# A change to a kernel

A Trainium2 kernel in Tile for eight cores. Each change is traced through the code before it is run; then its result is given, and at the end why.

## The reference

~~~python
import numpy as np
import jax
import jax.numpy as jnp
def _softmax(x, axis=-1):
    return jax.nn.softmax(x, axis=axis)
def _gelu(x):
    return jax.nn.gelu(x, approximate=True)
def _silu(x):
    return jax.nn.silu(x)
def _sigmoid(x):
    return jax.nn.sigmoid(x)
def _layernorm(x, axis=-1, eps=1e-05):
    m = jnp.mean(x, axis=axis, keepdims=True)
    v = jnp.var(x, axis=axis, keepdims=True)
    return (x - m) / jnp.sqrt(v + eps)
def _scatter_add(tgt, idx, src, axis=0):
    return tgt.at[idx].add(src)
def _segment_sum(src, seg, n):
    return jax.ops.segment_sum(src, seg, n)
kernel_name = 'mk_rec_standalone_d1_rec_r8_5ce131'
def setup_float32(seed: int=0):
    np.random.seed(seed)
    _w = jnp.asarray
    def _rec_inputs():
        import jax
        import jax.numpy as jnp
        _rk = jax.random.key(0)
        r_inputs = -0.00171016 + 1.00035 * jax.random.normal(jax.random.fold_in(_rk, 1), (512, 40, 32), jnp.float32)
        return r_inputs
    r_inputs = _rec_inputs()
    def _L0_rec_setup():
        import jax, jax.numpy as jnp
        import numpy as np
        B, F0, K = (256, 40, 32)
        CIN_SIZE = [200, 200]
        def _cin(inputs, params):
            Bb, F0_, Kk = inputs.shape
            res = inputs
            outs = []
            for wq, wk, wv, cw in params:
                x0_wk = inputs * wk
                x0_wv = inputs * wv
                xi_wq = res * wq
                phi = jnp.einsum('bfk,bgk->bkfg', x0_wk, xi_wq)
                alpha = jax.nn.softmax(phi, axis=2)
                x = alpha * jnp.transpose(x0_wv, (0, 2, 1))[:, :, :, None]
                x = x.reshape(Bb, Kk, -1)
                out = jnp.einsum('bkc,cj->bjk', x, cw[0])
                outs.append(out)
                res = out
            cat = jnp.concatenate(outs, axis=1)
            return cat.sum(axis=-1)
        key = jax.random.key(0)
        ks = jax.random.split(key, 1 + 4 * len(CIN_SIZE))
        field_num = [F0] + CIN_SIZE
        d = {'inputs': jax.random.normal(ks[0], (B, F0, K), dtype=jnp.float32)}
        for i in range(len(CIN_SIZE)):
            d[f'wq{i}'] = jax.random.normal(ks[1 + 4 * i], (1, field_num[i], K), dtype=jnp.float32) * 0.05
            d[f'wk{i}'] = jax.random.normal(ks[2 + 4 * i], (1, F0, K), dtype=jnp.float32) * 0.05
            d[f'wv{i}'] = jax.random.normal(ks[3 + 4 * i], (1, F0, K), dtype=jnp.float32) * 0.05
            lim = (6.0 / (F0 * field_num[i] + field_num[i + 1])) ** 0.5
            d[f'cw{i}'] = jax.random.uniform(ks[4 + 4 * i], (1, F0 * field_num[i], field_num[i + 1]), minval=-lim, maxval=lim, dtype=jnp.float32)
        return d
    _L0_rec_all = _L0_rec_setup()
    _L0_rec_in = {k: v for k, v in _L0_rec_all.items() if k in ('wq0', 'wk0', 'wv0', 'cw0', 'wq1', 'wk1', 'wv1', 'cw1')}
    del _L0_rec_all
    return {'r_inputs': r_inputs, 'L0_rec_wq0': _L0_rec_in['wq0'], 'L0_rec_wk0': _L0_rec_in['wk0'], 'L0_rec_wv0': _L0_rec_in['wv0'], 'L0_rec_cw0': _L0_rec_in['cw0'], 'L0_rec_wq1': _L0_rec_in['wq1'], 'L0_rec_wk1': _L0_rec_in['wk1'], 'L0_rec_wv1': _L0_rec_in['wv1'], 'L0_rec_cw1': _L0_rec_in['cw1']}
def reference_float32(r_inputs, L0_rec_wq0, L0_rec_wk0, L0_rec_wv0, L0_rec_cw0, L0_rec_wq1, L0_rec_wk1, L0_rec_wv1, L0_rec_cw1):
    import jax
    import jax.numpy as jnp
    def _L0_rec_ref(inputs, wq0, wk0, wv0, cw0, wq1, wk1, wv1, cw1):
        import jax, jax.numpy as jnp
        import numpy as np
        B, F0, K = (256, 40, 32)
        CIN_SIZE = [200, 200]
        def _cin(inputs, params):
            Bb, F0_, Kk = inputs.shape
            res = inputs
            outs = []
            for wq, wk, wv, cw in params:
                x0_wk = inputs * wk
                x0_wv = inputs * wv
                xi_wq = res * wq
                phi = jnp.einsum('bfk,bgk->bkfg', x0_wk, xi_wq)
                alpha = jax.nn.softmax(phi, axis=2)
                x = alpha * jnp.transpose(x0_wv, (0, 2, 1))[:, :, :, None]
                x = x.reshape(Bb, Kk, -1)
                out = jnp.einsum('bkc,cj->bjk', x, cw[0])
                outs.append(out)
                res = out
            cat = jnp.concatenate(outs, axis=1)
            return cat.sum(axis=-1)
        return _cin(inputs, [(wq0, wk0, wv0, cw0), (wq1, wk1, wv1, cw1)])
    y = _L0_rec_ref(r_inputs, L0_rec_wq0, L0_rec_wk0, L0_rec_wv0, L0_rec_cw0, L0_rec_wq1, L0_rec_wk1, L0_rec_wv1, L0_rec_cw1)
    return y
_drawn_inputs = setup_float32
def setup_float32(seed=0):
    import zlib
    import numpy as np
    out = dict(_drawn_inputs(seed))
    spreads = {}
    factors = {'L0_rec_wq0': 8.0, 'L0_rec_wk0': 8.0, 'L0_rec_wq1': 64.0, 'L0_rec_wk1': 64.0}
    for name, (base, spread) in spreads.items():
        noise = np.random.default_rng([zlib.crc32(name.encode()), seed]).standard_normal(out[name].shape)
        drawn = base * np.exp(spread * noise) if base else spread * noise
        out[name] = jnp.asarray(drawn.astype(out[name].dtype))
    for name, factor in factors.items():
        out[name] = (out[name] * factor).astype(out[name].dtype)
    return out
def setup_inputs():
    return {k: jnp.asarray(v).astype(jnp.bfloat16) for k, v in setup_float32(0).items()}
def reference(**inputs):
    out = reference_float32(**{k: v.astype(jnp.float32) for k, v in inputs.items()})
    return jax.tree.map(lambda v: v.astype(jnp.bfloat16), out)
~~~

## The kernel

This version passes the check below. Parts that the changes do not touch are left out, as marked.

~~~python
import numpy as np
import concourse.bass as bass
import concourse.tile as tile
from concourse import mybir
BF = mybir.dt.bfloat16
F32 = mybir.dt.float32
AF = mybir.ActivationFunctionType
OP = mybir.AluOpType
AX = mybir.AxisListType
def input_shard_spec():
    return {"r_inputs": (("core_a", "core_b", "hbm"), None, None)}
def _consts():
    p = np.arange(128)
    kk = np.arange(16)
    c32 = np.arange(32)
    c16 = np.arange(16)
    cols = {}
    cols["I"] = np.eye(128)
    cols["mkk"] = np.repeat((p[:, None] % 16 == kk[None, :]), 10, axis=1)
    cols["mk16"] = (p[:, None] % 16 == kk[None, :])
    cols["m8"] = (np.arange(40)[None, :] % 8 == p[:, None] // 16)
    cols["SA"] = (p[:, None] % 32 == p[None, :] % 32)
# ... lines 23 to 49 left out
def kernel(tc, ins, outs):
# ... lines 51 to 53 left out
    V, S, T, G = nc.vector, nc.scalar, nc.tensor, nc.gpsimd
    Q = nc.sync
# ... lines 56 to 59 left out
    ftab_d = nc.inline_tensor(ftab, name="ftab")
    def v(t, off, *dims, p0=0, pn=None):
        base = t[:]
        ps, pc = base.ap[0]
        pn = pc - p0 if pn is None else pn
        return bass.AP(base.tensor, base.offset + p0 * ps + off, [[ps, pn]] + [list(q) for q in dims])
    def d(t, off, *dims):
        base = t[:]
        return bass.AP(base.tensor, base.offset + off, [list(q) for q in dims])
    with contextlib.ExitStack() as es:
        P = lambda name, bufs, **kw: es.enter_context(tc.tile_pool(name=name, bufs=bufs, **kw))
        cp = P("cp", 1)
        hp = P("hp", 2)
        qp = P("qp", 2)
        ep = P("ep", 1)
# ... lines 75 to 78 left out
        def bankA():
            return pa.tile([128, 512], F32, name="pa")
        def bankB():
            return pb.tile([128, 512], F32, name="pb")
        def bankL2():
            return big.tile([128, 2, 512], F32, name="big")
        def bankL():
            t = big.tile([128, 2, 512], F32, name="big")
            return t[:, 0, :]
        S.preload_act_table_set("natural_log_exp_and_others")
        ct = cp.tile([128, ctab.shape[1]], BF, name="ct")
        ft = cp.tile([128, ftab.shape[1]], F32, name="ft")
        xn = cp.tile([80, 32, 32], BF, name="xn")
        wn = cp.tile([80, 5, 32], BF, name="wn")
        wqn = cp.tile([100, 2, 32], BF, name="wqn")
        NC1 = cn["SA"][0]
        NC2 = cn["Q0"][0]
        def C(n, p0=0, pn=128):
            o, w = cn[n]
            return ct[p0:p0 + pn, o:o + w]
        def CB(n, *dims):
            a = C(n)
            return bass.AP(a.tensor, a.offset, [list(a.ap[0])] + [list(q) for q in dims])
        def F(n, j=0, w=1):
            o, _ = fn[n]
            return ft[:, o + j:o + j + w]
        Q.dma_start(out=xn[:, 0:8, :], in_=d(x, 0, [32, 80], [2560, 8], [1, 32]))
        S.dma_start(out=wn[0:40, 0, :], in_=ins["L0_rec_wk0"][0, :, :])
        Q.dma_start(out=ct[:, 0:NC1], in_=ctab_d[:, 0:NC1])
        S.dma_start(out=wn[0:40, 1, :], in_=ins["L0_rec_wq0"][0, :, :])
        Q.dma_start(out=wn[0:40, 2, :], in_=ins["L0_rec_wv0"][0, :, :])
        S.dma_start(out=ft[:], in_=ftab_d[:])
        Q.dma_start(out=wn[40:80, 2, :], in_=ins["L0_rec_wv0"][0, :, :])
        S.dma_start(out=wn[0:40, 3, :], in_=ins["L0_rec_wk1"][0, :, :])
        Q.dma_start(out=ct[:, NC1:NC2], in_=ctab_d[:, NC1:NC2])
        S.dma_start(out=wqn[:], in_=d(ins["L0_rec_wq1"], 0, [32, 100], [3200, 2], [1, 32]))
        S.dma_start(out=wn[0:40, 4, :], in_=ins["L0_rec_wv1"][0, :, :])
        cw0a = cp.tile([128, 10, 200], BF, name="cw0a")
        cw0b = cp.tile([128, 3, 200], BF, name="cw0b")
        cw1a = cp.tile([128, 50, 200], BF, name="cw1a")
        cw1b = cp.tile([80, 20, 200], BF, name="cw1b")
        vsel = [cp.tile([128, 8, 192], BF, name=f"vsel{i}") for i in range(2)]
        dB = cp.tile([128, 32 * 160], BF, name="dB")
        qn = cp.tile([128, 32, 40], BF, name="qn")
        qbb = cp.tile([128, 32, 4, 8], BF, name="qbb")
        mine = cp.tile([128, 400], BF, name="mine")
        C0 = (0, 3, 6, 7)
        cw0 = ins["L0_rec_cw0"]
        cw1 = ins["L0_rec_cw1"]
        G.memset(cw0b[96:128, :, :], 0.0)
        for t in vsel:
            G.memset(t[:], 0.0)
        G.memset(mine[:], 0.0)
        Bd = dp.tile([8, 40, 200], BF, name="Bd")
        Vd = dp.tile([4, 4, 40, 128], BF, name="Vd")
        Wd = dp.tile([4, 4, 4, 4, 384], BF, name="Wd")
        Qd = [dp.tile([8, 128, 200], BF, name=f"Qd{h}") for h in range(4)]
        Rd = [dp.tile([128, 200], BF, name=f"Rd{q}") for q in range(16)]
        Xd = [dp.tile([16, 64, 200], BF, name=f"Xd{h}") for h in range(4)]
        def cwload(gate):
            G.tensor_copy(cw0a[:, 0, 0:1], gate)
            G.tensor_copy(ct[:, NC2:NC2 + 1], gate)
            G.tensor_copy(xn[:, 8, 0:1], gate[0:80])
            Q.dma_start(out=xn[:, 8:32, :], in_=d(x, 16 * 1280, [32, 80], [2560, 24], [1, 32]))
            for fj in range(4):
                G.dma_start(out=v(cw0a, 0, [200, 10], [1, 200], p0=32 * fj, pn=32),
                            in_=d(cw0, fj * 80000, [200, 32], [8000, 10], [1, 200]))
            G.dma_start(out=d(Bd, 0, [200, 40], [8000, 8], [1, 200]), in_=d(cw0, 6400, [8000, 40], [200, 8], [1, 200]))
            for c in range(4):
                o, n = (0, 600) if c < 3 else (400, 200)
                G.dma_start(out=v(cw0b, o, [1, n], p0=32 * c, pn=32),
                            in_=d(Bd, C0[c] * 200 + o, [2000, 4], [8000, 8], [1, n]))
            Q.dma_start(out=ct[:, NC2:], in_=ctab_d[:, NC2:])
        wt = {}
        def weights(l):
            wd = hp.tile([40, 2, 2, 8, 16], BF, name="wd", bufs=1)
            V.tensor_copy(v(wd, 0, [128, 4], [16, 8], [1, 16]), v(wn, l * 96, [16, 4], [0, 8], [1, 16], pn=40))
            yield
            ws = bankB()
            for i in range(4):
                kh, b2 = divmod(i, 2)
                T.matmul(ws[32 * i:32 * i + 32, 0:40], lhsT=v(wd, kh * 128, [1, 32]),
                         rhs=C("I", 0, 40)[:, 0:40], start=True, stop=True, skip_group_check=True)
            for kh in range(2):
                T.matmul(ws[:, 40 + kh * 40:80 + kh * 40], lhsT=v(wd, (2 + kh) * 128, [1, 128]),
                         rhs=C("I", 0, 40)[:, 0:40], start=True, stop=True, skip_group_check=True)
            yield
            if l == 0:
                wt["wks"] = cp.tile([128, 2, 40], F32, name="wks")
                wt["wq0s"] = cp.tile([128, 2, 2, 40], BF, name="wq0s")
            else:
                wt["wv1m"] = cp.tile([128, 2, 2, 2, 40], BF, name="wv1m")
            V.tensor_scalar(wt["wks"][:, l, :], ws[:, 0:40], F("sgn"), None, OP.mult)
            if l == 0:
                V.tensor_scalar(wt["wq0s"][:], v(ws, 40, [40, 2], [0, 2], [1, 40]), F("sgn"), None, OP.mult)
            else:
                for g in range(2):
                    V.tensor_tensor(wt["wv1m"][:, g], v(ws, 40, [40, 2], [0, 2], [1, 40]),
                                    CB("m8", [0, 2], [0, 2], [1, 40]), OP.mult)
        def weights1():
            wqd = hp.tile([100, 2, 2, 16, 8], BF, name="wqd", tag="qq", bufs=2)
            V.tensor_copy(v(wqd, 0, [128, 4], [8, 16], [1, 8]), v(wqn, 0, [16, 4], [1, 16], [0, 8]))
            yield
            wqp = bankB()
            for gh in range(2):
                for kh in range(2):
                    T.matmul(wqp[:, kh * 200 + gh * 100:kh * 200 + gh * 100 + 100], lhsT=v(wqd, (gh * 2 + kh) * 128, [1, 128]),
                             rhs=C("I", 0, 100)[:, 0:100], start=True, stop=True)
            yield
            wq1r = cp.tile([128, 400], BF, name="wq1r")
            V.tensor_copy(wq1r[:], wqp[:, 0:400])
            wt["wq1r"] = wq1r
        def run(g):
            for _ in g:
                pass
        st = {}
        hi = tc.high_priority
        def vload(h0, n):
            for h in range(h0, h0 + n):
                vn = hp.tile([80, 2, 16, 8], BF, name="vn")
                V.tensor_tensor(v(vn, 0, [128, 2], [1, 8], [8, 16]), v(xn, h * 256, [16, 2], [32, 8], [1, 16]),
                                v(wn, 64, [16, 2], [0, 8], [1, 16]), OP.mult)
                Q.dma_start(out=d(Vd, h * 20480, [128, 80], [10240, 2], [1, 128]), in_=vn[:])
            for c in range(4):
                Q.dma_start(out=d(Wd, c * 24576 + h0 * 1536, [384, n * 4], [6144, 4], [1, 384]),
                            in_=d(Vd, h0 * 20480 + C0[c] * 128, [5120, n * 4], [1280, 4], [1, 384]))
        def vread(h):
            vxa = hp.tile([128, 4, 10, 128], BF, name="vxa", bufs=1)
            for i in range(4):
                Q.dma_start(out=v(vxa, i * 1280, [1, 1280]), in_=d(Vd, h * 20480 + i * 5120, [1280, 4], [0, 32], [1, 1280]))
            vxb = hp.tile([128, 4, 384], BF, name="vxb", bufs=1)
            Q.dma_start(out=v(vxb, 0, [1, 1536]), in_=d(Wd, h * 1536, [6144, 16], [0, 8], [1, 1536]))
            st["vx", h] = vxa, vxb
        def preheat(n):
            L = bankL2()
            for u in range(n):
                T.matmul(L[:, u % 2, 0:400], lhsT=C("I"), rhs=ct[:, 0:400], start=True, stop=True, skip_group_check=True)
        def prep(h, steady=False):
            first, second = h == 0, h == 1
            xd = hp.tile([80, 8, 2, 8, 16], BF, name="xd", tag="xd", bufs=1)
            with hi():
                V.tensor_copy(v(xd, 0, [128, 16], [16, 8], [1, 16]), v(xn, h * 256, [16, 16], [0, 8], [1, 16]))
            yield 1
            xi = bankB() if steady else bankA()
            for g in range(8):
                for i in range(4):
                    kh, b2 = divmod(i, 2)
                    T.matmul(xi[32 * i:32 * i + 32, g * 40:g * 40 + 40], lhsT=v(xd, (g * 2 + kh) * 128, [1, 32]),
                             rhs=C("I", 0, 80)[:, b2 * 40:b2 * 40 + 40], start=True, stop=True, skip_group_check=True)
            xr = hp.tile([128, 32, 40], BF, name="xr", bufs=4)
            q0 = hp.tile([128, 32, 40], BF, name="q0", bufs=1)
            a0s = hp.tile([128, 8, 40], BF, name="a0s", bufs=1)
            a1d = hp.tile([128, 8, 40, 2], BF, name="a1d", bufs=4)
            def amake(l):
                tmp = hp.tile([128, 8, 40], F32, name="atmp", bufs=1)
                V.tensor_tensor(tmp[:], v(xi, 0, [40, 8], [1, 40]), v(wt["wks"], l * 40, [0, 8], [1, 40]), OP.mult)
                mx = hp.tile([128, 8], F32, name="amx", bufs=2)
                V.tensor_reduce(mx[:], tmp[:], AX.X, OP.max)
                if l == 0:
                    V.tensor_tensor(a0s[:], tmp[:], v(mx, 0, [1, 8], [0, 40]), OP.subtract)
                else:
                    V.tensor_tensor(a1d[:], v(tmp, 0, [40, 8], [1, 40], [0, 2]), v(mx, 0, [1, 8], [0, 40], [0, 2]), OP.subtract)
            def rep(u):
                L = big.tile([128, 2, 512], F32, name="big")
                for w in range(16):
                    g, i = divmod(u * 16 + w, 4)
                    kh, b2 = divmod(i, 2)
                    T.matmul(L[:, w // 8, w % 8 * 40:w % 8 * 40 + 40], lhsT=v(xd, (g * 2 + kh) * 128, [1, 128]),
                             rhs=C("I", 0, 80)[:, b2 * 40:b2 * 40 + 40], start=True, stop=True, skip_group_check=True)
                S.copy(v(xr, u * 640, [320, 2], [1, 320]), v(L, 0, [512, 2], [1, 320]))
            def qmake(u):
                V.tensor_tensor(v(q0, u * 640, [160, 4], [1, 160]), v(xr, u * 640, [160, 4], [1, 160]),
                                v(wt["wq0s"], 0, [0, 4], [1, 160]), OP.mult)
            def qpos():
                V.tensor_scalar(v(qn, 0, [1, 1280]), v(q0, 0, [1, 1280]), 0.0, None, OP.max)
                for fj in range(4):
                    V.tensor_scalar(v(qbb, fj * 8, [32, 32], [1, 8]), v(q0, 32, [40, 32], [1, 8]),
                                    F("mfj", fj), 0.0, OP.mult, OP.max)
            if first:
                rep(0)
                w0 = weights(0)
                next(w0)
                next(w0)
                rep(1)
                run(w0)
                amake(0)
                yield
                qmake(0)
                qmake(1)
            elif second:
# ... lines 269 to 273 left out
                qmake(1)
                qpos()
            else:
                amake(0)
                amake(1)
                for u in range(2):
                    rep(u)
                    qmake(u)
                qpos()
                yield 0
                yield 0
            if first:
                preheat(4)
            else:
                yield 1
            ab = bankB()
            for i in range(4):
                for fj in range(4):
                    T.matmul(ab[32 * fj:32 * fj + 32, i * 80:i * 80 + 80], lhsT=C("I")[:, 32 * i:32 * i + 32],
                             rhs=v(a0s, fj * 10, [40, 8], [1, 10]), start=True, stop=True, skip_group_check=True)
            aB = hp.tile([128, 8, 4, 10], BF, name="aB", bufs=1)
            with hi():
                V.tensor_copy(v(aB, 0, [10, 4], [40, 8], [1, 10]), v(ab, 0, [80, 4], [10, 8], [1, 10]))
            st["xr", h], st["a1d", h] = xr, a1d
            st["e0", h] = (ep.tile([128, 4, 10, 128], BF, name="e0a", bufs=2), ep.tile([128, 4, 3, 128], BF, name="e0b", bufs=2))
            for hh in range(2):
                V.tensor_tensor(v(dB, hh * 2560, [160, 16], [10, 16], [1, 10]), v(aB, hh * 160, [10, 16], [0, 16], [1, 10]),
                                CB("mkk", [0, 16], [10, 16], [1, 10]), OP.mult)
                if first and hh == 0:
                    qpos()
            if first:
                preheat(8)
            yield 0
            if first or second:
                amake(1)
            st["p", h] = True
        def l0unit(h, hh, u):
            e0a, e0b = st["e0", h]
            L = big.tile([128, 2, 512], F32, name="big")
            if u < 4:
                i = u
                for j in range(2):
                    for w in range(2):
                        blk = (hh * 4 + j * 2 + w) * 4 + i
                        for fj in range(4):
                            T.matmul(v(L, j * 512 + w, [32, 10], [2, 16], p0=32 * fj, pn=32),
                                     lhsT=v(qn, blk * 40, [1, 32], p0=32 * fj, pn=32),
                                     rhs=v(dB, blk * 160, [1, 10], [10, 16], p0=32 * fj, pn=32),
                                     start=True, stop=True, skip_group_check=True)
                S.activation(v(e0a, i * 1280 + hh * 4, [2, 2], [8, 160], [1, 2]), v(L, 0, [512, 2], [2, 160], [1, 2]), AF.Exp)
            else:
                for i in range(4):
                    for g in range(4):
                        blk = (hh * 4 + g) * 4 + i
                        for c in range(4):
                            T.matmul(v(L, i * 256 + g, [64, 3], [4, 16], p0=32 * c, pn=32), lhsT=v(qbb, blk * 32, [1, 32]),
                                     rhs=v(dB, blk * 160 + C0[c], [1, 3], [10, 16]), start=True, stop=True, skip_group_check=True)
                S.activation(v(e0b, hh * 4, [384, 4], [8, 48], [1, 4]), v(L, 0, [256, 4], [4, 48], [1, 4]), AF.Exp)
        def l0rest(h, first=False):
            e0a, e0b = st["e0", h]
            vxa, vxb = st["vx", h]
            r0 = hp.tile([128, 2, 512], BF, name="r0", bufs=1)
            def norm(i):
                V.tensor_tensor(e0a[:, i], e0a[:, i], v(r0, i * 128, [0, 10], [1, 128]), OP.mult)
                V.tensor_tensor(e0a[:, i], e0a[:, i], vxa[:, i], OP.mult)
            def normb():
                V.tensor_tensor(e0b[:], e0b[:], v(r0, 512, [128, 4], [0, 3], [1, 128]), OP.mult)
                V.tensor_tensor(e0b[:], e0b[:], v(vxb, 0, [384, 4], [1, 384]), OP.mult)
            def inv(sp, o, n):
                S.activation(v(sp, 0, [1, n]), v(sp, 0, [1, n]), AF.Ln)
                S.activation(v(r0, o, [1, n]), v(sp, 0, [1, n]), AF.Exp, scale=-1.0)
            def sumb(sp):
                for f in range(3):
                    T.matmul(v(sp, 0, [1, 512]), lhsT=C("SC" if f < 2 else "SB"), rhs=v(e0b, f * 128, [384, 4], [1, 128]),
                             start=(f == 0), stop=(f == 2), skip_group_check=True)
            o0 = hp.tile([128, 4, 200], BF, name="o0", bufs=1)
            qs = hp.tile([128, 4, 2, 200], BF, name="qs", bufs=1)
            Os = {}
            def contract(n0, n1):
                for nn in range(n0, n1):
                    i, n = divmod(nn, 13)
                    i2, w = divmod(i, 2)
                    if n == 0 and w == 0 and not first:
                        Os[i2] = bankB()
                    O = Os[i2]
                    l, r = (e0a[:, i, n, :], cw0a[:, n, :]) if n < 10 else (e0b[:, i, n - 10, :], cw0b[:, n - 10, :])
                    T.matmul(v(O, w * 200, [1, 200]), lhsT=l, rhs=r, start=(n == 0), stop=(n == 12), skip_group_check=True)
                    if n == 12 and w == 1:
                        qq = hp.tile([128, 2, 200], BF, name="qq", bufs=2)
                        with hi():
                            V.tensor_copy(o0[:, 2 * i2:2 * i2 + 2, :], v(O, 0, [200, 2], [1, 200]))
                            V.tensor_tensor(qq[:], o0[:, 2 * i2:2 * i2 + 2, :], v(wq1r, i2 * 200, [0, 2], [1, 200]), OP.mult)
                        if h < 2:
                            Os["q", i2] = qq
                            continue
                        with hi():
                            V.tensor_scalar(v(qs, i2 * 800, [400, 2], [1, 200]), qq[:], 0.0, None, OP.max)
                            V.tensor_scalar(v(qs, i2 * 800 + 200, [400, 2], [1, 200]), qq[:], -1.0, 0.0, OP.mult, OP.max)
                        Q.dma_start(out=d(Qd[h], i2 * 102400, [200, 128], [25600, 4], [1, 200]), in_=v(qs, i2 * 800, [200, 4], [1, 200]))
                        Q.dma_start(out=v(q1, 0, [1, 1600], p0=64 * i2, pn=64), in_=d(Qd[h], i2 * 102400, [1600, 64], [1, 1600]))
            def qsel(gp):
                L = bankL2()
                for g4 in range(4):
                    for i in range(4):
                        T.matmul(L[32 * i:32 * i + 32, g4 // 2, g4 % 2 * 200:g4 % 2 * 200 + 200], lhsT=C(f"Q{gp * 4 + g4}"),
                                 rhs=Os["q", i // 2][:, i % 2, :], start=True, stop=True, skip_group_check=True)
                S.activation(v(q1, gp * 800, [400, 2], [1, 400]), v(L, 0, [512, 2], [1, 400]), AF.Relu)
            st["q1", h] = q1 = hp.tile([128, 8, 200], BF, name="q1")
            if first:
                us = [(h, hh, u) for hh, u in ((0, 0), (0, 1), (0, 4), (1, 4), (1, 0), (1, 1), (0, 2), (1, 2), (0, 3), (1, 3))]
                for u in us[:3]:
                    l0unit(*u)
                w1, w2 = weights1(), weights(1)
                next(w2)
                next(w1)
                next(w2)
                l0unit(*us[3])
                run(w2)
                yield
                next(w1)
                l0unit(*us[4])
                run(w1)
                wq1r = wt["wq1r"]
                l0unit(*us[5])
                sp = bankA()
                sumb(sp)
                inv(sp, 512, 512)
                normb()
                for i in range(4):
                    sp = (bankB, bankA)[i % 2]()
                    for f in range(10):
                        T.matmul(sp[:, 0:128], lhsT=C("SA"), rhs=e0a[:, i, f, :], start=(f == 0), stop=(f == 9))
                    inv(sp, i * 128, 128)
                    norm(i)
                    yield
                    if i == 2:
                        OL = bankL2()
                        Os[0], Os[1] = OL[:, 0, :], OL[:, 1, :]
                        contract(0, 13)
                    for u in us[6 + 2 * i:8 + 2 * i]:
                        l0unit(*u)
                contract(13, 26)
                yield
                contract(26, 52)
                qsel(0)
                yield
                qsel(1)
                yield
            else:
                wq1r = wt["wq1r"]
                sp = bankB()
                for f in range(10):
                    T.matmul(sp[:], lhsT=C("SA"), rhs=v(e0a, f * 128, [1280, 4], [1, 128]), start=(f == 0), stop=(f == 9))
                    if f in (2, 5):
                        yield 1
                yield 0
                inv(sp, 0, 512)
                norm(0)
                yield 1
                sp = bankB()
                sumb(sp)
                yield 0
                inv(sp, 512, 512)
                normb()
                norm(1)
                yield 0
                norm(2)
                yield 1
                contract(0, 9)
                yield 1
                contract(9, 18)
                norm(3)
                yield 1
                contract(18, 26)
                yield 0
                yield 1
                contract(26, 35)
                yield 1
                contract(35, 44)
                yield 1
                contract(44, 52)
                yield 0
                if h < 2:
                    yield 1
                    qsel(0)
                    qsel(1)
                st["r", h] = True
                yield 0
                yield 0
                yield 1
            pp = bankB()
            for i in range(4):
                T.matmul(pp[32 * h:32 * h + 16, 0:200], lhsT=C(f"sb{i % 2}"), rhs=o0[:, i, :], start=(i == 0), stop=(i == 3))
            with hi():
                V.tensor_copy(mine[32 * h:32 * h + 16, 0:200], pp[32 * h:32 * h + 16, 0:200])
        def l1pre(q):
            h, ql = divmod(q, 4)
            a1d, xr = st["a1d", h], st["xr", h]
            d1 = qp.tile([128, 2, 40, 16], BF, name="d1")
            G.tensor_tensor(v(d1, 0, [16, 80], [2, 8], [1, 2]), v(a1d, ql * 160, [2, 80], [0, 8], [1, 2]),
                            CB("mk16", [0, 80], [2, 8], [1, 2]), OP.mult)
            st["d1", q] = d1
            st["e1", q] = ep.tile([128, 2, 4, 5, 200], BF, name="e1", bufs=3)
        def l1pair(q, n, gs=None):
            h, ql = divmod(q, 4)
            q1, d1, e1 = st["q1", h], st["d1", q], st["e1", q]
            def lmm(o, g, i, f5):
                T.matmul(o, lhsT=v(d1, g * 640 + f5 * 128, [1, 128], p0=32 * i, pn=32),
                         rhs=v(q1, (ql * 2 + g) * 200, [1, 200], p0=32 * i, pn=32), start=True, stop=True, skip_group_check=True)
            Ls = [bankL2() for _ in range(2)]
            for f in range(2 if gs is None else 1):
                for i in range(4):
                    g, f5 = (n // 2, n % 2 * 2 + f) if n < 4 else (f if gs is None else gs, 4)
                    lmm(Ls[i // 2][:, i % 2, f * 200:f * 200 + 200], g, i, f5)
            for j in range(2):
                if n < 4:
                    S.activation(v(e1, n // 2 * 4000 + j * 2000 + n % 2 * 400, [1000, 2], [1, 400]),
                                 v(Ls[j], 0, [512, 2], [1, 400]), AF.Exp)
                elif gs is None:
                    S.activation(v(e1, j * 2000 + 800, [1000, 2], [4000, 2], [1, 200]),
                                 v(Ls[j], 0, [512, 2], [200, 2], [1, 200]), AF.Exp)
# ... lines 495 to 497 left out
        def tailS(g):
            e1 = st["e1", 15]
            sp = (bankA, bankL)[g]()
            for f5 in range(5):
                for b2 in range(2):
                    for t in (2 * g, 2 * g + 1):
                        T.matmul(sp[32 * t:32 * t + 32, 0:200], lhsT=C(f"dK{b2}"),
                                 rhs=v(e1, (t * 2 + b2) * 1000 + f5 * 200, [1, 200]),
                                 start=(f5 == 0 and b2 == 0), stop=(f5 == 4 and b2 == 1), skip_group_check=True)
            st["tsp", g] = sp
        def tailR(g):
            sp = st["tsp", g]
            S.activation(sp[64 * g:64 * g + 64, 0:200], sp[64 * g:64 * g + 64, 0:200], AF.Ln)
            if g == 0:
                st["tr1"] = qp.tile([128, 200], BF, name="r1")
                st["trr"] = qp.tile([128, 8, 200], BF, name="rr")
            r1, rr = st["tr1"], st["trr"]
            S.activation(r1[64 * g:64 * g + 64, :], sp[64 * g:64 * g + 64, 0:200], AF.Exp, scale=-1.0)
            L = bankL2()
# ... lines 517 to 520 left out
        def tailN(g):
            e1, rr = st["e1", 15], st["trr"]
            for t in (2 * g, 2 * g + 1):
                V.tensor_tensor(v(e1, t * 2000, [1000, 2], [200, 5], [1, 200]), v(e1, t * 2000, [1000, 2], [200, 5], [1, 200]),
                                v(rr, t * 400, [200, 2], [0, 5], [1, 200]), OP.mult)
        def tailK(g):
# ... lines 527 to 539 left out
            xs = qp.tile([128, 2, 200], BF, name="xs")
# ... lines 541 to 546 left out
        def l1S(q, part):
            e1 = st["e1", q]
            if part == 0:
                st["sp", q] = pa.tile([128, 512], F32, name="pa")
            sp = st["sp", q]
            for f5 in (range(4) if part == 0 else (4,)):
                for b2 in range(2):
                    for t in range(4):
                        T.matmul(sp[32 * t:32 * t + 32, 0:200], lhsT=C(f"dK{b2}"),
                                 rhs=v(e1, (t * 2 + b2) * 1000 + f5 * 200, [1, 200]),
                                 start=(f5 == 0 and b2 == 0), stop=(f5 == 4 and b2 == 1), skip_group_check=True)
        def l1r(q):
            sp = st["sp", q]
            S.activation(sp[:, 0:200], sp[:, 0:200], AF.Ln)
            r1 = qp.tile([128, 200], BF, name="r1")
            S.activation(r1[:], sp[:, 0:200], AF.Exp, scale=-1.0)
            Q.dma_start(out=d(Rd[q], 0, [200, 8], [1600, 16], [1, 200]), in_=r1[:])
            rr = qp.tile([128, 8, 200], BF, name="rr")
            Q.dma_start(out=v(rr, 0, [1, 1600]), in_=d(Rd[q], 0, [0, 8], [1600, 16], [1, 1600]))
            st["rr", q] = rr
        def l1norm(q):
            h, ql = divmod(q, 4)
            e1, rr, vs = st["e1", q], st["rr", q], vsel[q % 2]
            V.tensor_tensor(v(vs, 0, [192, 8], [40, 5], [1, 8]), v(st["xr", h], ql * 320, [40, 8], [8, 5], [1, 8]),
                            v(wt["wv1m"], 0, [40, 8], [8, 5], [1, 8]), OP.mult)
            for t in range(4):
                V.tensor_tensor(v(e1, t * 2000, [1000, 2], [200, 5], [1, 200]), v(e1, t * 2000, [1000, 2], [200, 5], [1, 200]),
                                v(rr, t * 400, [200, 2], [0, 5], [1, 200]), OP.mult)
        def l1k(q):
            h, ql = divmod(q, 4)
            e1, vs = st["e1", q], vsel[q % 2]
            kp = pa.tile([128, 512], F32, name="pa")
# ... lines 579 to 591 left out
            xs = qp.tile([128, 2, 200], BF, name="xs")
# ... lines 593 to 596 left out
        def finload(h, nb):
            xa = hp.tile([128, 16, 50], BF, name="xa", bufs=1)
            xb = hp.tile([80, 16, 20], BF, name="xb", bufs=1)
            Q.dma_start(out=v(xa, 0, [50, nb], [1, 50]), in_=d(Xd[h], 0, [50, 128], [12800, nb], [1, 50]))
            Q.dma_start(out=v(xb, 0, [20, nb], [1, 20]), in_=d(Xd[h], 6400, [20, 80], [12800, nb], [1, 20]))
            st["xa"] = xa, xb
        def fin(h):
# ... lines 604 to 612 left out
            seq = [[("a", c) for c in range(50) if c % 4 == i] + [("b", c) for c in range(20) if c % 4 == i] for i in range(4)]
            for n in range(max(len(s) for s in seq)):
                for i in range(4):
                    if n >= len(seq[i]):
                        continue
                    ty, c = seq[i][n]
                    if ty == "a":
                        lhsT, rhs = v(xa, c, [50, 16]), cw1a[:, c, :]
                    else:
                        lhsT, rhs = v(xb, c, [20, 16]), cw1b[:, c, :]
                    T.matmul(fp[32 * i:32 * i + 16, 0:200], lhsT=lhsT, rhs=rhs, start=False, stop=(n == len(seq[i]) - 1),
                             skip_group_check=True)
                if n in (6, 12):
                    yield 1
            yield 0
            fs = hp.tile([128, 200], F32, name="fs", bufs=1)
            with hi():
                V.tensor_copy(fs[:], fp[:, 0:200])
            if h < 3:
                yield 0
                yield 1
            f2 = bankB()
            o = 32 * h if h < 3 else 0
            T.matmul(f2[o:o + 16, 0:200], lhsT=F("sC", 0, 16), rhs=fs[:], start=True, stop=True)
            with hi():
                if h < 3:
                    V.tensor_copy(mine[o:o + 16, 200:400], f2[o:o + 16, 0:200])
                else:
                    V.tensor_copy(mine2[:], f2[0:16, 0:200])
        B = []
        WAIT = 3
        MARGIN = 8
        def warm(n=2):
            t = bankB()
            for _ in range(n):
                T.matmul(t[:, 0:400], lhsT=C("I"), rhs=ct[:, 0:400], start=True, stop=True)
        pend = {"w": 1, "n": 0, "slot": 0}
        NPREP, NREST = 6, 20
        def bstep(light=False):
            while B:
                if light and pend["w"]:
                    return
                try:
                    pend["w"] = next(B[0])
                    pend["n"] += 1
                    return
# ... lines 659 to 663 left out
        def late():
            for h in range(1, 4):
                if ("r", h) not in st:
                    todo = NREST - st.get(("n", h), 0)
                    if ("p", h) not in st:
                        todo += NPREP
                    if ("u", h) not in st:
                        todo += 6
                    return todo - (20 * h - MARGIN - pend["slot"])
            return -99
        def units(h):
            return [(h, hh, u) for hh in range(2) for u in range(5)]
        def rest(h):
            st["n", h] = 0
            for w in l0rest(h):
                st["n", h] += 1
                yield w
        E = mybir.EngineType
        with tc.manual_schedule(engines={E.PE, E.Activation, E.DVE}):
            g0, g1 = prep(0), prep(1)
            next(g0)
            next(g0)
            vload(0, 1)
            vread(0)
            cwload(st["vx", 0][0][:, 0, 0, 0:1])
            next(g0)
            r0g = l0rest(0, True)
            next(r0g)
            run(g0)
            next(r0g)
            next(g1)
            next(r0g)
            l1pre(0)
            vload(1, 3)
            next(r0g)
            next(r0g)
            next(g1)
            next(r0g)
            vread(1)
            next(r0g)
            next(g1)
            next(r0g)
            next(g1)
            run(g1)
            run(r0g)
        r1g = rest(1)
        def after(h, g, load=False):
            if load:
                vread(h)
            while ("u", h) not in st:
                yield 0
            yield from g
        def loadw():
            for n in range(5):
                G.tensor_copy(cw1a[:, n * 10, 0:1], st["d1", n + 1][:, 0, 0, 0:1])
                G.dma_start(out=v(cw1a, n * 2000, [1, 2000]), in_=d(cw1, n * 2000, [10000, 128], [1, 2000]))
                yield
            G.tensor_copy(cw1b[:, 0, 0:1], st["d1", 6][0:80, 0, 0, 0:1])
            G.dma_start(out=v(cw1b, 0, [1, 4000]), in_=d(cw1, 32 * 40000, [4000, 80], [1, 4000]))
        lw = loadw()
        mine2 = cp.tile([16, 200], BF, name="mine2")
        B.extend([after(1, prep(2, steady=True)), r1g, after(2, prep(3, steady=True)), after(2, rest(2), True), after(3, rest(3), True)])
        B.extend([fin(0), fin(1)])
        us = []
        with tc.manual_schedule(engines={mybir.EngineType.PE, mybir.EngineType.Activation}):
            for q in range(16):
# ... lines 730 to 733 left out
                if 1 <= q < 7:
                    next(lw, None)
                for s in range(5):
                    if q < 15:
                        l1pair(q, s)
                    elif s == 2:
                        l1pair(q, 4, 0)
                    else:
                        l1pair(q, (0, 1, 0, 2, 3)[s])
                    if s == 0 and q > 0:
# ... lines 744 to 759 left out
                    if q == 15 and s == 3:
                        tailS(0)
                    if us:
                        for _ in range(2):
                            hu = us[0][0]
                            l0unit(*us.pop(0))
                            if not us:
                                st["u", hu] = True
                        if not us or not st.get("nob"):
                            bstep()
                    for h in (1, 2, 3):
                        if ("p", h) in st and ("u0", h) not in st and not us:
                            st["p", h] += 1 if h > 1 else 2
                            if st["p", h] > WAIT:
                                st["u0", h] = True
                                us = units(h)
                    if (q, s) == (13, 4):
                        B.append(fin(2))
# ... lines 778 to 793 left out
        every2 = hp.tile([16, 8, 200], BF, name="every2", tag="qs", bufs=1)
        every = hp.tile([128, 8, 400], BF, name="every", tag="vxa", bufs=1)
# ... lines 796 to 807 left out
        Q.dma_start(out=d(out, 48 * 400 + 200, [400, 16], [64 * 400, 8], [1, 200]), in_=every2[:])
~~~

## The check

Each version is built for the chip and then run in the instruction-level simulator with its race detector on. The run must end, and the outputs must be finite and agree with the reference within bounds. A version can fail by a data race, a semaphore race, a deadlock, NaN or inf, wrong values, a read of memory that it has not written, or a refusal by the build. The simulator fills memory that was never written with NaN and refuses most reads of bytes that still belong to an earlier tile. Tile gives a tile its slot at its first write; tiles of one tag take their slots in the order in which the code first writes them, while other ready work may be reordered; a deadlock over slots is found when the kernel is built. The race detector takes semaphore waits and drains, with what follows from them, as order. Queue order serves between TensorE's matmuls and transposes, except in the row-tile case below; on another engine it does not order a compute instruction's write after an earlier compute instruction's read, whatever the distance. It also counts as data races, when nothing orders them, two engines on one PSUM bank and 32-partition quadrant, reads included; two matmuls from different row tiles of one tiling mode into one bank and quadrant; and two Pool instructions in which different Q7 cores both read or both write the same 16 partitions, the cores being counted from each operand's start partition. A wait on an engine's compute instruction covers its earlier compute instructions. Most reads of SBUF or PSUM bytes last written under another tensor's name are refused, padding included.

## Change 1, to the kernel above

~~~diff
--- before.py
+++ after.py
@@ -135,14 +135,14 @@
         Qd = [dp.tile([8, 128, 200], BF, name=f"Qd{h}") for h in range(4)]
         Rd = [dp.tile([128, 200], BF, name=f"Rd{q}") for q in range(16)]
         Xd = [dp.tile([16, 64, 200], BF, name=f"Xd{h}") for h in range(4)]
-        def cwload(gate):
+        def cwload(gate, gate2):
             G.tensor_copy(cw0a[:, 0, 0:1], gate)
-            G.tensor_copy(ct[:, NC2:NC2 + 1], gate)
             G.tensor_copy(xn[:, 8, 0:1], gate[0:80])
-            Q.dma_start(out=xn[:, 8:32, :], in_=d(x, 16 * 1280, [32, 80], [2560, 24], [1, 32]))
+            G.tensor_copy(ct[:, NC2:NC2 + 1], gate2)
             for fj in range(4):
                 G.dma_start(out=v(cw0a, 0, [200, 10], [1, 200], p0=32 * fj, pn=32),
                             in_=d(cw0, fj * 80000, [200, 32], [8000, 10], [1, 200]))
+            G.dma_start(out=xn[:, 8:32, :], in_=d(x, 16 * 1280, [32, 80], [2560, 24], [1, 32]))
             G.dma_start(out=d(Bd, 0, [200, 40], [8000, 8], [1, 200]), in_=d(cw0, 6400, [8000, 40], [200, 8], [1, 200]))
             for c in range(4):
                 o, n = (0, 600) if c < 3 else (400, 200)
@@ -179,7 +179,7 @@
             wqd = hp.tile([100, 2, 2, 16, 8], BF, name="wqd", tag="qq", bufs=2)
             V.tensor_copy(v(wqd, 0, [128, 4], [8, 16], [1, 8]), v(wqn, 0, [16, 4], [1, 16], [0, 8]))
             yield
-            wqp = bankB()
+            wqp = bankL()
             for gh in range(2):
                 for kh in range(2):
                     T.matmul(wqp[:, kh * 200 + gh * 100:kh * 200 + gh * 100 + 100], lhsT=v(wqd, (gh * 2 + kh) * 128, [1, 128]),
@@ -195,7 +195,7 @@
         hi = tc.high_priority
         def vload(h0, n):
             for h in range(h0, h0 + n):
-                vn = hp.tile([80, 2, 16, 8], BF, name="vn")
+                vn = hp.tile([80, 2, 16, 8], BF, name="vn", bufs=4)
                 V.tensor_tensor(v(vn, 0, [128, 2], [1, 8], [8, 16]), v(xn, h * 256, [16, 2], [32, 8], [1, 16]),
                                 v(wn, 64, [16, 2], [0, 8], [1, 16]), OP.mult)
                 Q.dma_start(out=d(Vd, h * 20480, [128, 80], [10240, 2], [1, 128]), in_=vn[:])
@@ -249,8 +249,9 @@
             def qmake(u):
                 V.tensor_tensor(v(q0, u * 640, [160, 4], [1, 160]), v(xr, u * 640, [160, 4], [1, 160]),
                                 v(wt["wq0s"], 0, [0, 4], [1, 160]), OP.mult)
-            def qpos():
-                V.tensor_scalar(v(qn, 0, [1, 1280]), v(q0, 0, [1, 1280]), 0.0, None, OP.max)
+            def qpos(both=True):
+                if both:
+                    V.tensor_scalar(v(qn, 0, [1, 1280]), v(q0, 0, [1, 1280]), 0.0, None, OP.max)
                 for fj in range(4):
                     V.tensor_scalar(v(qbb, fj * 8, [32, 32], [1, 8]), v(q0, 32, [40, 32], [1, 8]),
                                     F("mfj", fj), 0.0, OP.mult, OP.max)
@@ -300,8 +301,9 @@
                 V.tensor_tensor(v(dB, hh * 2560, [160, 16], [10, 16], [1, 10]), v(aB, hh * 160, [10, 16], [0, 16], [1, 10]),
                                 CB("mkk", [0, 16], [10, 16], [1, 10]), OP.mult)
                 if first and hh == 0:
-                    qpos()
+                    V.tensor_scalar(v(qn, 0, [1, 1280]), v(q0, 0, [1, 1280]), 0.0, None, OP.max)
             if first:
+                qpos(False)
                 preheat(8)
             yield 0
             if first or second:
@@ -380,41 +382,48 @@
                 S.activation(v(q1, gp * 800, [400, 2], [1, 400]), v(L, 0, [512, 2], [1, 400]), AF.Relu)
             st["q1", h] = q1 = hp.tile([128, 8, 200], BF, name="q1")
             if first:
-                us = [(h, hh, u) for hh, u in ((0, 0), (0, 1), (0, 4), (1, 4), (1, 0), (1, 1), (0, 2), (1, 2), (0, 3), (1, 3))]
-                for u in us[:3]:
-                    l0unit(*u)
+                def total(i, bank):
+                    sp = bank()
+                    for f in range(10):
+                        T.matmul(sp[:, 0:128], lhsT=C("SA"), rhs=e0a[:, i, f, :], start=(f == 0), stop=(f == 9))
+                    inv(sp, i * 128, 128)
+                for i in range(4):
+                    l0unit(0, 0, i)
                 w1, w2 = weights1(), weights(1)
                 next(w2)
                 next(w1)
                 next(w2)
-                l0unit(*us[3])
+                l0unit(0, 1, 0)
                 run(w2)
                 yield
                 next(w1)
-                l0unit(*us[4])
                 run(w1)
                 wq1r = wt["wq1r"]
-                l0unit(*us[5])
-                sp = bankA()
+                total(0, bankB)
+                norm(0)
+                l0unit(0, 1, 1)
+                total(1, bankA)
+                norm(1)
+                l0unit(0, 0, 4)
+                l0unit(0, 1, 4)
+                sp = bankB()
                 sumb(sp)
                 inv(sp, 512, 512)
                 normb()
-                for i in range(4):
-                    sp = (bankB, bankA)[i % 2]()
-                    for f in range(10):
-                        T.matmul(sp[:, 0:128], lhsT=C("SA"), rhs=e0a[:, i, f, :], start=(f == 0), stop=(f == 9))
-                    inv(sp, i * 128, 128)
-                    norm(i)
-                    yield
-                    if i == 2:
-                        OL = bankL2()
-                        Os[0], Os[1] = OL[:, 0, :], OL[:, 1, :]
-                        contract(0, 13)
-                    for u in us[6 + 2 * i:8 + 2 * i]:
-                        l0unit(*u)
-                contract(13, 26)
                 yield
-                contract(26, 52)
+                l0unit(0, 1, 2)
+                total(2, bankA)
+                norm(2)
+                l0unit(0, 1, 3)
+                total(3, bankB)
+                OL = bankL2()
+                Os[0], Os[1] = OL[:, 0, :], OL[:, 1, :]
+                for i, n0, n1 in ((0, 0, 10), (1, 0, 10), (0, 10, 13), (1, 10, 13)):
+                    contract(13 * i + n0, 13 * i + n1)
+                norm(3)
+                contract(26, 39)
+                yield
+                contract(39, 52)
                 qsel(0)
                 yield
                 qsel(1)
@@ -685,26 +694,23 @@
             next(g0)
             vload(0, 1)
             vread(0)
-            cwload(st["vx", 0][0][:, 0, 0, 0:1])
+            cwload(wt["wks"][:, 0, 0:1], st["vx", 0][0][:, 0, 0, 0:1])
             next(g0)
             r0g = l0rest(0, True)
             next(r0g)
             run(g0)
             next(r0g)
             next(g1)
-            next(r0g)
             l1pre(0)
-            vload(1, 3)
-            next(r0g)
             next(r0g)
             next(g1)
-            next(r0g)
-            vread(1)
             next(r0g)
             next(g1)
             next(r0g)
             next(g1)
             run(g1)
+            vload(1, 3)
+            vread(1)
             run(r0g)
         r1g = rest(1)
         def after(h, g, load=False):
~~~

### Trace

1. The diff, hunk by hunk.
 - `cwload(gate, gate2)`: `cw0a` and `xn` are gated by `gate`, `ct[:, NC2:NC2 + 1]` by `gate2`. The `xn[:, 8:32, :]` load moves from Q to G, behind the four `cw0a` loads.
 - `weights1`: `wqp` moves from tag `pb` to bank 0 of a `big` tile.
 - `vload`: `vn` gets `bufs=4`.
 - `qpos(both=True)`: the `qn` line becomes optional.
 - `prep`, first batch: `qn` is written between the two `dB` halves, `qbb` after both.
 - `l0rest`, `first` branch: the units, the sums (`total`) and the norms are reordered, and `contract` is called in pieces for blocks 0 and 1, sharing `OL` bank 0.
 - Main sequence: `cwload` gets `wt["wks"][:, 0, 0:1]` as gate. Two `next(r0g)` go, and `vload(1, 3)` and `vread(1)` move after `run(g1)`.

2. Gates. Is `wks` written before G reads it? The second `next(g0)` runs `w0` to its end, with `V.tensor_scalar(wt["wks"][:, l, :], ws[:, 0:40], ...)` for l = 0, so column [0, 0] has a writer on 128 partitions. It is fp32 in SBUF, copied to bf16 by Pool, which has no PSUM operand here. `gate[0:80]` gives 80 partitions for `xn`. `gate2` is `vxa[:, 0, 0, 0:1]`, loaded by `vread(0)` just before, from `Vd` filled by `vload(0, 1)`. None of these sources waits on the new G work. `xn[:, 8, 0:1]` is written by Pool and then overwritten by the load; Tile orders that pair. The first reader of blocks 8 to 15 is `prep(1)`, which comes later in the code. Closed.

3. `wqp` in `big`. `bankL` returns `t[:, 0, :]`, shape [128, 512], and the four matmuls fill columns 0-99, 100-199, 200-299 and 300-399. `V.tensor_copy(wq1r[:], wqp[:, 0:400])` reads exactly those. Both steps now run back to back, and `wq1r` exists before any `contract`. The operand is an access pattern and slicing is all that is asked of it. Closed by the column count.

4. `vn`. One slot is 2·16·8·2 = 512 bytes per partition; two further slots at most give 1 KiB more. Three tiles of `vload(1, 3)` and one of `vload(0, 1)` each get a slot.

5. `qn` and `qbb`. Does a unit read either before its writer? `qn` is written inside the `hh == 0` trip and `qbb` by `qpos(False)` before `yield 0`. The first `next(r0g)` comes after that `next(g0)`, so units 0 to 3 and unit 4 find them written. Closed.

6. Generator counts. Yields in the new first branch: after `run(w2)`, after `normb()`, after `contract(26, 39)`, after `qsel(0)`, after `qsel(1)`; five. The main sequence holds five `next(r0g)` before `run(r0g)`, which then only runs the `pp` sums. `g1` still gets four `next` and a `run`. Could `vread(1)`, with `vxa` at `bufs=1`, wait on a reader written after it? All of `norm(0..3)` and `normb` lie before the third yield, so every reader of the old `vxa` and `vxb` precedes it. No cycle over that slot.

7. `amake(1)` of batch 0 in `run(g0)` reads `wks` row 1; `run(w2)` precedes the first yield, so it is written. `xi` in `pa` gets its last read there; `total(1, bankA)` comes after. The next `xi`, for batch 1, is made on the second `next(g1)`, after `total(2, bankA)` has been fully consumed by `inv`. (Lines 269 to 273 of `prep` are left out; nothing here rests on them.)

8. Softmax sums. `total(i)` needs both `l0unit(0, 0, i)` and `l0unit(0, 1, i)`. For i = 0: both issued before the first yield. For i = 1: `l0unit(0, 1, 1)` precedes it. For i = 2 and 3: `l0unit(0, 1, 2)` and `(0, 1, 3)` each precede theirs. `sumb` follows both unit-4 calls. `norm(i)` reads `r0` columns i·128 to i·128 + 127, written by `inv(sp, i * 128, 128)`. Each block is normalised before it is contracted: 0, 1 and 2 before the `OL` matmuls, 3 before `contract(39, 52)`. Closed.

9. The split contraction. The loop is `((0, 0, 10), (1, 0, 10), (0, 10, 13), (1, 10, 13))`, so the calls are `contract(0, 10)`, `contract(13, 23)`, `contract(10, 13)`, `contract(23, 26)`. With `divmod(nn, 13)`, nn 0-9 is block 0, n 0-9; nn 13-22 is block 1, n 0-9; nn 10-12 is block 0, n 10-12; nn 23-25 is block 1, n 10-12. Both blocks have i2 = 0, so `O = Os[0] = OL[:, 0, :]`, one 2 KiB bank. Block 0 (w = 0) writes columns 0-199, block 1 (w = 1) columns 200-399, each on all 128 partitions since `lhsT` has 128 columns. Do the two open groups disturb each other?

10. The flags are `start=(n == 0), stop=(n == 12)`. Block 0 starts at nn = 0: bits of the bank cleared, then set on columns 0-199; nn 1-9 accumulate. At nn = 13, n = 0 again gives `start=True` in the same bank and all four quadrants. The Trainium skill's PSUM page states that such a first matmul clears the written-bits of the whole 2 KiB bank over the quadrants it touches, leaving the data, and that the other group's next matmul without the flag overwrites its partial sum. So columns 0-199 lose their bits while holding ten products.

11. Followed on: nn = 10 (n = 10, `start=False`) finds those bits clear, overwrites columns 0-199 with the single `cw0b[:, 0, :]` product and sets the bits. nn = 11 and 12 add to it. Block 0 ends with 3 of 13 products; the ten from `cw0a` are gone. Block 1 is sound: no start follows nn = 13 in this bank before nn = 25. `skip_group_check=True` is on the matmul, so this call asks for no group check. TensorE writes land in issue order, and PE is under `manual_schedule`, so the order is fixed.

12. Where it goes. At nn = 25, n = 12 and w = 1 copy `O` into `o0[:, 0:2, :]`. `o0[:, 0, :]` feeds the `pp` sum, hence `mine`, and through `qq` feeds `qsel(0)` and the second layer. The values remain finite. Blocks 2 and 3 run as `contract(26, 39)` then `contract(39, 52)`, block 2 complete before block 3 starts in bank 1, so they are right.

13. Weighing. Gates, slots, generator counts and the moved loads each closed on a line, and no unordered access or cycle turned up. The clearing of block 0's bits occurs on every schedule, and loses the products of ten of thirteen f-steps for one of the four blocks of batch 0, in both layers' outputs. A comparison with the reference should show finite but wrong rows.

Verdict before the run: it gives wrong values (chance of passing: 3 in 100).

### Result

The version gave wrong values.

~~~text
AssertionError: relative error 1.732198e-01 > 2e-2
assert 0.1732197510360692 < 0.02
~~~

## Trying a fix

Steps 10 and 11 found it: block 1's `start` clears block 0's bits mid-sum, and the relative error 0.1732 against 0.02 follows. A repair must leave one start per shared bank; taking it from `w == 1` preserves the new order, which running whole blocks would undo.

~~~diff
--- before.py
+++ after.py
@@ -360,5 +360,5 @@
                     O = Os[i2]
                     l, r = (e0a[:, i, n, :], cw0a[:, n, :]) if n < 10 else (e0b[:, i, n - 10, :], cw0b[:, n - 10, :])
-                    T.matmul(v(O, w * 200, [1, 200]), lhsT=l, rhs=r, start=(n == 0), stop=(n == 12), skip_group_check=True)
+                    T.matmul(v(O, w * 200, [1, 200]), lhsT=l, rhs=r, start=(n == 0 and w == 0), stop=(n == 12), skip_group_check=True)
                     if n == 12 and w == 1:
                         qq = hp.tile([128, 2, 200], BF, name="qq", bufs=2)
~~~

Block 0 starts each bank and clears all its bits, so block 1's first product overwrites columns 200 to 399 and its later ones add, while columns 0 to 199 keep their bits. The later batches, which run block by block, give the same sums. No tile, space or order changes. The remaining risks are that the simulator treats an unstarted group on a new tile differently, or that a second wrong value was hidden. Chance of passing: 90 in 100.

The patched version passed the check.

The run confirms the cause and the patch, though not on a chip; it cures the fault and keeps the new order. Block 1 now relies on block 0's start coming first. "A repair must leave one start per shared bank" is too strong: blocks 2 and 3 each started in bank 1 soundly, one whole block after the other, and separate banks would do too. "Block 0 starts each bank" holds for bank 0; block 2 starts bank 1.

## Why change 1 failed

The deciding rule is on the Trainium skill's PSUM page: a starting matmul clears the written-bits, not the data, of its whole bank in the quadrants it writes. Before the change `contract(0, 13)` finished block 0 before `contract(13, 26)` began, so no later product had to add to the cleared columns. The page reports the same lost sum measured on trn2, with no error raised, so a chip would be harmed (not run).

The trace in hindsight. The forecast of the trace was right, and steps 10 and 11 decided it.

Step 1 miscounts in "Two `next(r0g)` go": the diff removes three, leaving five of eight. Step 6 counts those five correctly, so nothing later rests on the slip. The count in step 4 stands: 4 slots against 2, 1024 bytes more.

Step 7 sets the left-out lines of `prep` aside. The failing run reached the comparison, which settles the doubts about slots and deadlock in steps 4 and 6. The patched version passed with one changed line, so the other hunks hid no second fault that this check finds.

To carry over. When accumulation groups that share a PSUM bank and quadrants are reordered or split, list the matmuls in issue order and check that no group's `start=True` falls between another group's first and last matmul there.
